# Zeroing of the two padding columns of the shared x1 buffer, which is allocated once as fp32r and once as fp32

A Trainium2 kernel in raw Bass, reviewed for correctness before it was run.

## The reference

~~~python
import numpy as np
import jax
import jax.numpy as jnp
def _softmax(x, axis=-1):
    return jax.nn.softmax(x, axis=axis)
def _gelu(x):
    return jax.nn.gelu(x, approximate=True)
def _silu(x):
    return jax.nn.silu(x)
def _sigmoid(x):
    return jax.nn.sigmoid(x)
def _layernorm(x, axis=-1, eps=1e-05):
    m = jnp.mean(x, axis=axis, keepdims=True)
    v = jnp.var(x, axis=axis, keepdims=True)
    return (x - m) / jnp.sqrt(v + eps)
def _scatter_add(tgt, idx, src, axis=0):
    return tgt.at[idx].add(src)
def _segment_sum(src, seg, n):
    return jax.ops.segment_sum(src, seg, n)
kernel_name = 'mk_seq_postln_d2_jaxref_r8_92897b'
def setup_inputs(seed: int=0):
    np.random.seed(seed)
    _w = jnp.asarray
    def _L0_attn_setup():
        import jax, jax.numpy as jnp
        import numpy as np
        EPS = 0.0001
        def mp_normalize(x, axis):
            red = int(np.prod([x.shape[a] for a in axis])) if isinstance(axis, (list, tuple)) else x.shape[axis]
            w = jnp.sqrt(jnp.sum(jnp.square(x.astype(jnp.float32)), axis=axis, keepdims=True))
            w = EPS + w / np.sqrt(red)
            return x / w.astype(x.dtype)
        def mp_linear(x, w, gain):
            fan_in = w.shape[1]
            wn = mp_normalize(w.astype(jnp.float32), axis=(1,)) * (gain / np.sqrt(fan_in))
            return jnp.einsum('bse,oe->bso', x, wn.astype(x.dtype))
        def attention(query, gain, w_q, w_k, w_v, w_o, num_heads=16, attn_balance=0.5):
            B, S, E = query.shape
            hd = E // num_heads
            res = query
            q = mp_linear(query, w_q, gain).reshape(B, S, num_heads, hd).transpose(0, 2, 1, 3)
            k = mp_linear(query, w_k, gain).reshape(B, S, num_heads, hd).transpose(0, 2, 1, 3)
            v = mp_linear(query, w_v, gain).reshape(B, S, num_heads, hd).transpose(0, 2, 1, 3)
            q = mp_normalize(q, axis=(3,))
            k = mp_normalize(k, axis=(3,))
            scores = jnp.einsum('bnsh,bnsk->bnhk', q, k / np.sqrt(S))
            attn = jax.nn.softmax(scores, axis=3)
            o = jnp.einsum('bnhk,bnsk->bnsh', attn, v)
            o = o.transpose(0, 2, 1, 3).reshape(B, S, E)
            out = mp_linear(o, w_o, gain)
            t = attn_balance
            return (res * (1.0 - t) + out * t) / np.sqrt((1 - t) ** 2 + t ** 2)
        key = jax.random.key(seed)
        ks = jax.random.split(key, 5)
        B, S, E = (4, 512, 128)
        return {'query': jax.random.normal(ks[0], (B, S, E), dtype=jnp.float32), 'gain': jnp.float32(1.0), 'w_q': jax.random.normal(ks[1], (E, E), dtype=jnp.float32), 'w_k': jax.random.normal(ks[2], (E, E), dtype=jnp.float32), 'w_v': jax.random.normal(ks[3], (E, E), dtype=jnp.float32), 'w_o': jax.random.normal(ks[4], (E, E), dtype=jnp.float32)}
    _L0_attn_in = _L0_attn_setup()
    def _L0_ffn_setup():
        import jax, jax.numpy as jnp
        import numpy as np
        DIM = 128
        def _reference_tuple_inner(x, W_r, W_k, W_v, mu_r, mu_k):
            B, T, C = x.shape
            x_prev = jnp.concatenate([jnp.zeros((B, 1, C), x.dtype), x[:, :-1, :]], axis=1)
            xr = mu_r * x + (1.0 - mu_r) * x_prev
            xk = mu_k * x + (1.0 - mu_k) * x_prev
            r = jax.nn.sigmoid(jnp.einsum('btc,dc->btd', xr, W_r))
            k = jnp.einsum('btc,dc->btd', xk, W_k)
            k_act = jnp.square(jax.nn.relu(k))
            out = r * jnp.einsum('btc,dc->btd', k_act, W_v)
            new_state = x[:, -1, :]
            return (out, new_state)
        key = jax.random.key(seed)
        ks = jax.random.split(key, 6)
        B, T, C = (8, 256, DIM)
        x = jax.random.normal(ks[0], (B, T, C), dtype=jnp.float32)
        s = 1.0 / np.sqrt(C)
        W_r = jax.random.uniform(ks[1], (C, C), jnp.float32, -s, s)
        W_k = jax.random.uniform(ks[2], (C, C), jnp.float32, -s, s)
        W_v = jax.random.uniform(ks[3], (C, C), jnp.float32, -s, s)
        mu_r = jax.random.uniform(ks[4], (C,), jnp.float32)
        mu_k = jax.random.uniform(ks[5], (C,), jnp.float32)
        return {'x': x, 'W_r': W_r, 'W_k': W_k, 'W_v': W_v, 'mu_r': mu_r, 'mu_k': mu_k}
    _L0_ffn_in = _L0_ffn_setup()
    def _L1_attn_setup():
        import jax, jax.numpy as jnp
        import numpy as np
        B_SZ, L, D, N, H = (2, 256, 128, 16, 128)
        def celu(x):
            return jnp.where(x > 0, x, jnp.expm1(x))
        def _reference_tuple_inner(x, W1, b1, W2, b2, W3, b3, Wl1, bl1, Wl2, bl2, Wf1, bf1, Wf2, bf2, state_init, A):
            b = x.shape[0]
            lifted = jnp.tanh(jax.nn.relu(x @ Wl1 + bl1) @ Wl2 + bl2)
            combined = jnp.concatenate([x, lifted], axis=-1)
            x_trans = jax.nn.relu(combined @ Wf1 + bf1) @ Wf2 + bf2
            h_prev = jnp.broadcast_to(state_init, (b,) + state_init.shape[1:])
            Bm = x_trans @ W2 + b2
            Cm = x_trans @ W3 + b3
            delta = jax.nn.softplus(x_trans @ W1 + b1)
            dB = delta[..., :, None] * Bm[..., None, :]
            dA = jnp.exp(-celu(delta[..., :, None] * A[None, None]))
            h_new = dA * h_prev[:, None] + x_trans[..., None] * dB
            output = jnp.einsum('bln,bldn->bld', Cm, h_new)
            last_h_state = h_new[:, -1]
            return (output, last_h_state)
        key = jax.random.key(seed)
        ks = jax.random.split(key, 16)
        s = lambda fan_in: 1.0 / np.sqrt(fan_in)
        inp = {'x': jax.random.normal(ks[0], (B_SZ, L, D), jnp.float32), 'W1': jax.random.normal(ks[1], (D, D), jnp.float32) * s(D), 'b1': jnp.zeros((D,), jnp.float32), 'W2': jax.random.normal(ks[2], (D, N), jnp.float32) * s(D), 'b2': jnp.zeros((N,), jnp.float32), 'W3': jax.random.normal(ks[3], (D, N), jnp.float32) * s(D), 'b3': jnp.zeros((N,), jnp.float32), 'Wl1': jax.random.normal(ks[4], (D, H), jnp.float32) * s(D), 'bl1': jnp.zeros((H,), jnp.float32), 'Wl2': jax.random.normal(ks[5], (H, D), jnp.float32) * s(H), 'bl2': jnp.zeros((D,), jnp.float32), 'Wf1': jax.random.normal(ks[6], (2 * D, H), jnp.float32) * s(2 * D), 'bf1': jnp.zeros((H,), jnp.float32), 'Wf2': jax.random.normal(ks[7], (H, D), jnp.float32) * s(H), 'bf2': jnp.zeros((D,), jnp.float32), 'state_init': jnp.zeros((1, D, N), jnp.float32), 'A': jax.random.normal(ks[8], (D, N), jnp.float32) * np.sqrt(2.0 / N)}
        return inp
    _L1_attn_in = _L1_attn_setup()
    def _L1_ffn_setup():
        import jax, jax.numpy as jnp
        import numpy as np
        D_IN, D_HID = (128, 512)
        def _ternary(key, shape):
            return jax.random.randint(key, shape, -1, 2).astype(jnp.float32)
        def _tlin(x, w, s):
            return jnp.einsum('bsi,oi->bso', x, w) * s
        key = jax.random.key(seed)
        ks = jax.random.split(key, 12)
        inv = lambda fan: 1.0 / np.sqrt(fan).astype(np.float32)
        return {'x': jax.random.normal(ks[0], (4, 256, D_IN), dtype=jnp.float32), 'w1_w': _ternary(ks[1], (D_HID, D_IN)), 'w1_s': jax.random.uniform(ks[2], (D_HID,), dtype=jnp.float32) * inv(D_IN), 'w2_w': _ternary(ks[3], (D_HID, D_IN)), 'w2_s': jax.random.uniform(ks[4], (D_HID,), dtype=jnp.float32) * inv(D_IN), 'h1_w': _ternary(ks[5], (D_HID, D_HID)), 'h1_s': jax.random.uniform(ks[6], (D_HID,), dtype=jnp.float32) * inv(D_HID), 'h2_w': _ternary(ks[7], (D_HID, D_HID)), 'h2_s': jax.random.uniform(ks[8], (D_HID,), dtype=jnp.float32) * inv(D_HID), 'w3_w': _ternary(ks[9], (D_IN, D_HID)), 'w3_s': jax.random.uniform(ks[10], (D_IN,), dtype=jnp.float32) * inv(D_HID)}
    _L1_ffn_in = _L1_ffn_setup()
    _d = {'L0_attn_query': _L0_attn_in['query'], 'L0_attn_gain': _L0_attn_in['gain'], 'L0_attn_w_q': _L0_attn_in['w_q'], 'L0_attn_w_k': _L0_attn_in['w_k'], 'L0_attn_w_v': _L0_attn_in['w_v'], 'L0_attn_w_o': _L0_attn_in['w_o'], 'L0_ffn_W_r': _L0_ffn_in['W_r'], 'L0_ffn_W_k': _L0_ffn_in['W_k'], 'L0_ffn_W_v': _L0_ffn_in['W_v'], 'L0_ffn_mu_r': _L0_ffn_in['mu_r'], 'L0_ffn_mu_k': _L0_ffn_in['mu_k'], 'L1_attn_W1': _L1_attn_in['W1'], 'L1_attn_b1': _L1_attn_in['b1'], 'L1_attn_W2': _L1_attn_in['W2'], 'L1_attn_b2': _L1_attn_in['b2'], 'L1_attn_W3': _L1_attn_in['W3'], 'L1_attn_b3': _L1_attn_in['b3'], 'L1_attn_Wl1': _L1_attn_in['Wl1'], 'L1_attn_bl1': _L1_attn_in['bl1'], 'L1_attn_Wl2': _L1_attn_in['Wl2'], 'L1_attn_bl2': _L1_attn_in['bl2'], 'L1_attn_Wf1': _L1_attn_in['Wf1'], 'L1_attn_bf1': _L1_attn_in['bf1'], 'L1_attn_Wf2': _L1_attn_in['Wf2'], 'L1_attn_bf2': _L1_attn_in['bf2'], 'L1_attn_state_init': _L1_attn_in['state_init'], 'L1_attn_A': _L1_attn_in['A'], 'L1_ffn_w1_w': _L1_ffn_in['w1_w'], 'L1_ffn_w1_s': _L1_ffn_in['w1_s'], 'L1_ffn_w2_w': _L1_ffn_in['w2_w'], 'L1_ffn_w2_s': _L1_ffn_in['w2_s'], 'L1_ffn_h1_w': _L1_ffn_in['h1_w'], 'L1_ffn_h1_s': _L1_ffn_in['h1_s'], 'L1_ffn_h2_w': _L1_ffn_in['h2_w'], 'L1_ffn_h2_s': _L1_ffn_in['h2_s'], 'L1_ffn_w3_w': _L1_ffn_in['w3_w'], 'L1_ffn_w3_s': _L1_ffn_in['w3_s']}
    _x0 = _d['L0_attn_query']
    _d['L0_attn_query'] = jax.random.normal(jax.random.fold_in(jax.random.key(seed), 1), (1, 2048, 128), dtype=_x0.dtype)
    del _x0
    return _d
def reference(L0_attn_query, L0_attn_gain, L0_attn_w_q, L0_attn_w_k, L0_attn_w_v, L0_attn_w_o, L0_ffn_W_r, L0_ffn_W_k, L0_ffn_W_v, L0_ffn_mu_r, L0_ffn_mu_k, L1_attn_W1, L1_attn_b1, L1_attn_W2, L1_attn_b2, L1_attn_W3, L1_attn_b3, L1_attn_Wl1, L1_attn_bl1, L1_attn_Wl2, L1_attn_bl2, L1_attn_Wf1, L1_attn_bf1, L1_attn_Wf2, L1_attn_bf2, L1_attn_state_init, L1_attn_A, L1_ffn_w1_w, L1_ffn_w1_s, L1_ffn_w2_w, L1_ffn_w2_s, L1_ffn_h1_w, L1_ffn_h1_s, L1_ffn_h2_w, L1_ffn_h2_s, L1_ffn_w3_w, L1_ffn_w3_s):
    def _L0_attn_ref(query, gain, w_q, w_k, w_v, w_o):
        import jax, jax.numpy as jnp
        import numpy as np
        EPS = 0.0001
        def mp_normalize(x, axis):
            red = int(np.prod([x.shape[a] for a in axis])) if isinstance(axis, (list, tuple)) else x.shape[axis]
            w = jnp.sqrt(jnp.sum(jnp.square(x.astype(jnp.float32)), axis=axis, keepdims=True))
            w = EPS + w / np.sqrt(red)
            return x / w.astype(x.dtype)
        def mp_linear(x, w, gain):
            fan_in = w.shape[1]
            wn = mp_normalize(w.astype(jnp.float32), axis=(1,)) * (gain / np.sqrt(fan_in))
            return jnp.einsum('bse,oe->bso', x, wn.astype(x.dtype))
        def attention(query, gain, w_q, w_k, w_v, w_o, num_heads=16, attn_balance=0.5):
            B, S, E = query.shape
            hd = E // num_heads
            res = query
            q = mp_linear(query, w_q, gain).reshape(B, S, num_heads, hd).transpose(0, 2, 1, 3)
            k = mp_linear(query, w_k, gain).reshape(B, S, num_heads, hd).transpose(0, 2, 1, 3)
            v = mp_linear(query, w_v, gain).reshape(B, S, num_heads, hd).transpose(0, 2, 1, 3)
            q = mp_normalize(q, axis=(3,))
            k = mp_normalize(k, axis=(3,))
            scores = jnp.einsum('bnsh,bnsk->bnhk', q, k / np.sqrt(S))
            attn = jax.nn.softmax(scores, axis=3)
            o = jnp.einsum('bnhk,bnsk->bnsh', attn, v)
            o = o.transpose(0, 2, 1, 3).reshape(B, S, E)
            out = mp_linear(o, w_o, gain)
            t = attn_balance
            return (res * (1.0 - t) + out * t) / np.sqrt((1 - t) ** 2 + t ** 2)
        return attention(query, gain, w_q, w_k, w_v, w_o)
    def _L0_ffn_ref(x, W_r, W_k, W_v, mu_r, mu_k):
        import jax, jax.numpy as jnp
        import numpy as np
        DIM = 128
        def _reference_tuple_inner(x, W_r, W_k, W_v, mu_r, mu_k):
            B, T, C = x.shape
            x_prev = jnp.concatenate([jnp.zeros((B, 1, C), x.dtype), x[:, :-1, :]], axis=1)
            xr = mu_r * x + (1.0 - mu_r) * x_prev
            xk = mu_k * x + (1.0 - mu_k) * x_prev
            r = jax.nn.sigmoid(jnp.einsum('btc,dc->btd', xr, W_r))
            k = jnp.einsum('btc,dc->btd', xk, W_k)
            k_act = jnp.square(jax.nn.relu(k))
            out = r * jnp.einsum('btc,dc->btd', k_act, W_v)
            new_state = x[:, -1, :]
            return (out, new_state)
        return _reference_tuple_inner(x, W_r, W_k, W_v, mu_r, mu_k)[0]
    def _L1_attn_ref(x, W1, b1, W2, b2, W3, b3, Wl1, bl1, Wl2, bl2, Wf1, bf1, Wf2, bf2, state_init, A):
        import jax, jax.numpy as jnp
        import numpy as np
        B_SZ, L, D, N, H = (2, 256, 128, 16, 128)
        def celu(x):
            return jnp.where(x > 0, x, jnp.expm1(x))
        def _reference_tuple_inner(x, W1, b1, W2, b2, W3, b3, Wl1, bl1, Wl2, bl2, Wf1, bf1, Wf2, bf2, state_init, A):
            b = x.shape[0]
            lifted = jnp.tanh(jax.nn.relu(x @ Wl1 + bl1) @ Wl2 + bl2)
            combined = jnp.concatenate([x, lifted], axis=-1)
            x_trans = jax.nn.relu(combined @ Wf1 + bf1) @ Wf2 + bf2
            h_prev = jnp.broadcast_to(state_init, (b,) + state_init.shape[1:])
            Bm = x_trans @ W2 + b2
            Cm = x_trans @ W3 + b3
            delta = jax.nn.softplus(x_trans @ W1 + b1)
            dB = delta[..., :, None] * Bm[..., None, :]
            dA = jnp.exp(-celu(delta[..., :, None] * A[None, None]))
            h_new = dA * h_prev[:, None] + x_trans[..., None] * dB
            output = jnp.einsum('bln,bldn->bld', Cm, h_new)
            last_h_state = h_new[:, -1]
            return (output, last_h_state)
        return _reference_tuple_inner(x, W1, b1, W2, b2, W3, b3, Wl1, bl1, Wl2, bl2, Wf1, bf1, Wf2, bf2, state_init, A)[0]
    def _L1_ffn_ref(x, w1_w, w1_s, w2_w, w2_s, h1_w, h1_s, h2_w, h2_s, w3_w, w3_s):
        import jax, jax.numpy as jnp
        import numpy as np
        D_IN, D_HID = (128, 512)
        def _ternary(key, shape):
            return jax.random.randint(key, shape, -1, 2).astype(jnp.float32)
        def _tlin(x, w, s):
            return jnp.einsum('bsi,oi->bso', x, w) * s
        h = jax.nn.silu(_tlin(x, w1_w, w1_s)) * _tlin(x, w2_w, w2_s)
        h = jax.nn.gelu(_tlin(h, h1_w, h1_s), approximate=False)
        h = jax.nn.gelu(_tlin(h, h2_w, h2_s), approximate=False)
        return _tlin(h, w3_w, w3_s)
    x = L0_attn_query
    x = _layernorm(x + _L0_attn_ref(x, L0_attn_gain, L0_attn_w_q, L0_attn_w_k, L0_attn_w_v, L0_attn_w_o), axis=-1)
    x = _layernorm(x + _L0_ffn_ref(x, L0_ffn_W_r, L0_ffn_W_k, L0_ffn_W_v, L0_ffn_mu_r, L0_ffn_mu_k), axis=-1)
    x = _layernorm(x + _L1_attn_ref(x, L1_attn_W1, L1_attn_b1, L1_attn_W2, L1_attn_b2, L1_attn_W3, L1_attn_b3, L1_attn_Wl1, L1_attn_bl1, L1_attn_Wl2, L1_attn_bl2, L1_attn_Wf1, L1_attn_bf1, L1_attn_Wf2, L1_attn_bf2, L1_attn_state_init, L1_attn_A), axis=-1)
    x = _layernorm(x + _L1_ffn_ref(x, L1_ffn_w1_w, L1_ffn_w1_s, L1_ffn_w2_w, L1_ffn_w2_s, L1_ffn_h1_w, L1_ffn_h1_s, L1_ffn_h2_w, L1_ffn_h2_s, L1_ffn_w3_w, L1_ffn_w3_s), axis=-1)
    return x
_drawn_inputs = setup_inputs
def setup_inputs(seed=0):
    import zlib
    import numpy as np
    out = dict(_drawn_inputs(seed))
    spreads = {'L1_attn_b1': (0.0, 0.1),
     'L1_attn_b2': (0.0, 0.1),
     'L1_attn_b3': (0.0, 0.1),
     'L1_attn_bl1': (0.0, 0.1),
     'L1_attn_bl2': (0.0, 0.1),
     'L1_attn_bf1': (0.0, 0.1),
     'L1_attn_bf2': (0.0, 0.1),
     'L1_attn_state_init': (0.0, 0.1)}
    factors = {'L0_ffn_mu_r': 5.19,
     'L1_ffn_w1_w': 8.0,
     'L1_ffn_w1_s': 8.0,
     'L1_ffn_w2_w': 8.0,
     'L1_ffn_w2_s': 8.0,
     'L1_ffn_h1_w': 8.0,
     'L1_ffn_h1_s': 8.0,
     'L1_ffn_h2_w': 8.0,
     'L1_ffn_h2_s': 8.0,
     'L1_ffn_w3_w': 8.0,
     'L1_ffn_w3_s': 8.0}
    for name, (base, spread) in spreads.items():
        noise = np.random.default_rng([zlib.crc32(name.encode()), seed]).standard_normal(out[name].shape)
        drawn = base * np.exp(spread * noise) if base else spread * noise
        out[name] = jnp.asarray(drawn.astype(out[name].dtype))
    for name, factor in factors.items():
        out[name] = (out[name] * factor).astype(out[name].dtype)
    return out
~~~

## The kernel before

This version read memory that it had not written, or went out of bounds:

~~~text
RuntimeError: Attempt to read data for sbuf tensor x1r_f32_52 (id: 50) accessed memory that's potentially conflicting with
  - x1r (line 38, 
~~~

Parts that the change does not touch are left out, as marked.

~~~python
from contextlib import ExitStack
import numpy as np
import concourse.bass as bass
from concourse import mybir
F32 = mybir.dt.float32
F32R = mybir.dt.float32r
ALU = mybir.AluOpType
ACT = mybir.ActivationFunctionType
AX = mybir.AxisListType
P = 128
CH = 512
HEADS = 16
HD = P // HEADS
NS = 16
GN = 2
NG = NS // GN
EPS_MP = 1e-4
EPS_LN = 1e-5
LN_EXP = "natural_log_exp_and_others"
MU_R, MU_K, BL1, BL2, BF1, BF2, B1, S3, S1, S2, SH1, SH2, B23 = 0, 1, 2, 3, 4, 5, 6, 7, 8, 12, 16, 20, 24
A_COL = 25
GAIN_COL = A_COL + NS
NSMALL = GAIN_COL + 1
def build(nc, t, out):
    x_d = t["x"]
    out_d = out.rearrange("a (n p) c -> (a p) n c", p=P)
    T = x_d.shape[1]
    NCH = T // CH
    NT = T // P
    TPC = CH // P
    HID = t["w_mlp"].shape[2]
    KH = HID // P
# ... lines 33 to 35 left out
    with ctx:
        def sb(name, shape, dt=F32):
            return ctx.enter_context(nc.sbuf_tensor(name, shape, dt))
        def sem(name):
            return ctx.enter_context(nc.semaphore(name))
        ps = ctx.enter_context(nc.psum_tensor("ps", [P, 8, CH], F32))
# ... lines 42 to 74 left out
        NFILL = (nfill + 3) // 4
        LOW_SPANS = ((0, 4), (4, 6), (6, 8), (8, 11))
        NLOW = len(LOW_SPANS)
# ... lines 78 to 91 left out
        lr, l_f32 = sb_and_f32("lr", T)
        x1r, x1_f32 = sb_and_f32("x1r", T + 2)
        xr = sb("xr", [P, 2, T], F32R)
        bx1, bs1, bs2, bs3, bx2, bxt, bdl = [sb(n, [P, T]) for n in ("bx1", "bs1", "bs2", "bs3", "bx2", "bxt", "bdl")]
# ... lines 96 to 99 left out
        FILL = T // HID
        slot = [xr[:, :, :].rearrange("p s (k n) -> p s k n", k=KH),
                x1r[:, :, 2:].rearrange("p s (k n) -> p s k n", k=KH),
                tr[:, :, :].rearrange("p s (k n) -> p s k n", k=KH)]
        vbuf = [b.rearrange("p (k n) -> p k n", k=GN)
                for b in (bx1[:, :], bx2[:, :], bs2[:, :], x1_f32[:, 0, 2:], x1_f32[:, 1, 2:],
                          bs1[:, :], bs3[:, :])]
        NB = len(vbuf)
# ... lines 108 to 110 left out
        D_BANK = (4, 5, 6, 7)
        DELTA_BANK, SUM_BANK = 4, 6
# ... lines 113 to 118 left out
        ld_wa, ld_vec, ld_w0, ld_w1, ld_h0, stored = [
            sem(n) for n in ("ld_wa", "ld_vec", "ld_w0", "ld_w1", "ld_h0", "stored")]
        pads, ident_ok, mask_ok, consts = [sem(n) for n in ("pads", "ident_ok", "mask_ok", "consts")]
        wnorm_ok, wo_step, ws_ok, wT_mm, wqk_hi, wqk_lo, woT_ok = [
            sem(n) for n in ("wnorm_ok", "wo_step", "ws_ok", "wT_mm", "wqk_hi",
# ... lines 124 to 158 left out
        def cs(c):
            return slice(c * CH, (c + 1) * CH)
        def full(b):
            return b.bitcast(F32)
        def mm3(dst, w, xs, start=True, stop=True):
# ... lines 164 to 177 left out
        SOFTPLUS_TOP = 30.0
# ... lines 179 to 183 left out
        NE = NG * NCH // 2
        POOL_ADDS = tuple(e for e in range(NE - 1) if e % 2 == 0 or e > 2)
        def adds_up_to(e):
            return sum(a <= e for a in POOL_ADDS)
        NORM_GROUPS = ((0, NCH), (NCH, NCH + 2), (NCH + 2, 2 * NCH))
        def fill_span(j):
            return j * FILL, min((j + 1) * FILL, nfill)
        PAIR = 6 * KH
        RING_BANKS = (4, 5, 2, 3, 0, 1)
        RING = len(RING_BANKS)
        OUT_BANK = 6
        VAR_BANK = (4, 5, 6, 7)
        FLAG_BANK = 0
# ... lines 197 to 240 left out
        def _(pool):
# ... lines 242 to 262 left out
            pool.wait_ge(h0f_ok, 1)
            g.tensor_copy(h0T[0:64, :], full(h0hi[0:64, :])).then_inc(h0f_ok, 1)
            pool.wait_ge(h0f_ok, 2)
            g.tensor_tensor(h0T[64:96, :], h0T[64:96, :], full(h0hi[64:96, :]), ALU.subtract).then_inc(h0f_ok, 1)
            pool.wait_ge(h0f_ok, 3)
            f0, f1 = fill_span(0)
# ... lines 269 to 272 left out
            def c_parts(c):
                pool.wait_ge(c_full, c + 1)
                g.tensor_copy(tr[0:96, 0, cs(c)], bs3[0:96, cs(c)]).then_inc(c_hi, 1)
                pool.wait_ge(c_hi, c + 1)
                g.tensor_tensor(tr[32:64, 0, cs(c)], bs3[32:64, cs(c)], full(tr[32:64, 0, cs(c)]),
                                ALU.subtract).then_inc(c_lo, 1)
                pool.wait_ge(c_lo, c + 1)
# ... lines 280 to 327 left out
            for i in range(NCH // 2):
                for stage in range(3):
                    for k in range(2):
                        for o in range(KH):
# ... lines 332 to 335 left out
                            sl = slot[(2 * stage + k) % 3]
                            g.tensor_tensor(sl[:, 1, o, :], hbuf[k][:, o, :], full(sl[:, 0, o, :]),
                                            ALU.subtract).then_inc(m_lo_p, 1)
        @block.scalar
        def _(act):
# ... lines 341 to 373 left out
            act.wait_ge(smax_ok, 1)
            a.activation(prob[:, :], sm[:, :], ACT.Exp, bias=smax[:, :], accum_out=ssum[:, :]).then_inc(exp_ok, 1)
            state_weights(9, 11)
            act.wait_ge(u_mm, 1)
            a.activation(u_sb[:, :], ps[:, 1, 0:P], ACT.Copy).then_inc(u_ok, 1)
            act.wait_ge(ld_w1, 16)
            a.activation(w1[:, :, 0, :], w1raw[:, :, :], ACT.Copy).then_inc(w1_hi, 1)
            def fill_high(f0, f1):
                act.wait_ge(ld_f[f0 // FILL], 16)
                a.activation(wf[:, f0:f1, 0, :], wf_raw[:, f0:f1, :], ACT.Copy).then_inc(fill_hi, 1)
            fill_high(*fill_span(1))
            def low_magnitude(j):
                f0, f1 = LOW_SPANS[j]
                act.wait_ge(fill_lo, f1)
                if j:
                    act.wait_ge(low_ok, j)
                a.activation(magnitudes[:, 0:(f1 - f0) * HID].rearrange("p (f c) -> p f c", c=HID),
                             full(wf[:, f0:f1, 1, :]), ACT.Abs, accum_out=low_max[:, j:j + 1]).then_inc(low_ok, 1)
            def square(mm_sem, sq_sem, c):
                act.wait_ge(mm_sem, c + 1)
                a.activation(bs1[:, cs(c)], ps[:, 4 + c, :], ACT.Square).then_inc(sq_sem, 1)
            def rstd_of(var_sem, ln_sem, rs_sem, c):
                act.wait_ge(var_sem, c + 1)
                a.activation(bs2[:, cs(c)], ps[:, c, :], ACT.Ln, bias=eps_ln[:, :]).then_inc(ln_sem, 1)
                act.wait_ge(ln_sem, c + 1)
                a.activation(bs2[:, cs(c)], bs2[:, cs(c)], ACT.Exp, scale=-0.5).then_inc(rs_sem, 1)
            square(y1_mm, y1_sq, 0)
            for c in range(NCH):
                if c + 1 < NCH:
                    square(y1_mm, y1_sq, c + 1)
                rstd_of(y1_var, y1_ln, y1_rs, c)
            def receptance(c):
                act.wait_ge(rec_mm, c + 1)
                act.wait_ge(y1_var, c + 1)
                a.activation(bs1[:, cs(c)], ps[:, c, :], ACT.Tanh, scale=0.5).then_inc(th_ok, 1)
            def key_relu(c):
                act.wait_ge(key_mm, c + 1)
                a.activation(bs2[:, cs(c)], ps[:, 4 + c, :], ACT.Relu).then_inc(relu_ok, 1)
            def key_square(c):
                act.wait_ge(relu_ok, c + 1)
                a.activation(bs3[:, cs(c)], bs2[:, cs(c)], ACT.Square).then_inc(k2_ok, 1)
            def layer1(c):
                act.wait_ge(l1_mm, c + 1)
                a.activation(bs1[:, cs(c)], ps[:, 4 + c, :], ACT.Relu, bias=vec[:, BL1:BL1 + 1]).then_inc(l1_ok, 1)
            def layer2(c):
                act.wait_ge(l2_mm, c + 1)
                a.activation(bs3[:, cs(c)], ps[:, c, :], ACT.Tanh, bias=vec[:, BL2:BL2 + 1]).then_inc(l2_ok, 1)
            def fusion(c):
                act.wait_ge(f1_mm, c + 1)
                a.activation(bs1[:, cs(c)], ps[:, 4 + c, :], ACT.Relu, bias=vec[:, BF1:BF1 + 1]).then_inc(f1_ok, 1)
            def log_exp(c, count=1):
                s = slice(c * CH, (c + count) * CH)
                act.wait_ge(d_min, c + count)
                a.activation(bs1[:, s], bs1[:, s], ACT.Exp).then_inc(d_exp, count)
            def log_ln(c, count=1):
                s = slice(c * CH, (c + count) * CH)
                act.wait_ge(d_exp, c + count)
                a.activation(bs1[:, s], bs1[:, s], ACT.Ln, bias=1.0).then_inc(d_ln, count)
            act.preload_act_table(ACT.Tanh)
            receptance(0)
            key_relu(0)
            key_relu(1)
            key_square(0)
            receptance(1)
            key_square(1)
            low_magnitude(0)
            receptance(2)
            key_relu(2)
            key_relu(3)
            key_square(2)
            key_square(3)
            receptance(3)
            square(y2_mm, y2_sq, 0)
            square(y2_mm, y2_sq, 1)
            act.preload_act_table_set(LN_EXP)
            rstd_of(y2_var, y2_ln, y2_rs, 0)
            square(y2_mm, y2_sq, 2)
            rstd_of(y2_var, y2_ln, y2_rs, 1)
            fill_high(2 * FILL, 2 * FILL + 1)
            square(y2_mm, y2_sq, 3)
            rstd_of(y2_var, y2_ln, y2_rs, 2)
            layer1(0)
            rstd_of(y2_var, y2_ln, y2_rs, 3)
            layer1(1)
            act.preload_act_table(ACT.Tanh)
            layer2(0)
            layer2(1)
            layer1(2)
            low_magnitude(1)
            fusion(0)
            fill_high(2 * FILL + 1, 2 * FILL + 2)
            fusion(1)
            layer1(3)
            low_magnitude(2)
            layer2(2)
            layer2(3)
            act.preload_act_table_set(LN_EXP)
            def c_copy(c, count=1):
                act.wait_ge(c_mm, c + count)
                s = slice(c * CH, (c + count) * CH)
                a.activation(bs3[0:96, s].rearrange("p (k n) -> p k n", n=CH), ps[0:96, c:c + count, :],
                             ACT.Identity, bias=vec[0:96, B23:B23 + 1]).then_inc(c_full, count)
            def state_t(e):
                if e == 0:
                    act.wait_ge(d_ok, 2)
                if e == 5:
                    act.wait_ge(d_ok, NCH)
                if e == 6:
                    act.wait_ge(c_lo, NCH)
                if e >= NB:
                    act.wait_ge(e_sum, 2 * (e - NB + 1))
                for j, n in enumerate(group_states(e)):
                    a.activation(vbuf[e % NB][:, j, :], bdl[:, pair_tokens(e)], ACT.Exp,
                                 scale=amin[:, n:n + 1]).then_inc(e_t, 1)
            def state_da(e):
                on_pool = (e + 1) * GN - v_by_dve(e)
                act.wait_ge(e_v, v_by_dve(e))
                if on_pool:
                    act.wait_ge(e_vp, on_pool)
                a.activation(vbuf[e % NB][:, :, :], vbuf[e % NB][:, :, :], ACT.Exp, scale=-1.0, bias=1.0).then_inc(e_da, 1)
            def y3_square(c):
                act.wait_ge(e_sum, 2 * NG * (c // 2 + 1) - 1 + c % 2)
                a.activation(bdl[:, cs(c)], ps[:, SUM_BANK + c % 2, :], ACT.Square).then_inc(y3_sq, 1)
            def y3_log(c):
                act.wait_ge(y3_var, c + 1)
                a.activation(bdl[:, cs(c)], ps[:, VAR_BANK[c], :], ACT.Ln, bias=eps_ln[:, :]).then_inc(y3_ln, 1)
            def y3_rstd(c):
                act.wait_ge(y3_ln, c + 1)
                a.activation(bdl[:, cs(c)], bdl[:, cs(c)], ACT.Exp, scale=-0.5).then_inc(y3_rs, 1)
            log_exp(0)
            fill_high(2 * FILL + 2, 2 * FILL + 3)
            log_ln(0)
            log_exp(1)
            c_copy(0)
            log_ln(1)
            c_copy(1)
            act.wait_ge(a_ok, 2)
            fusion(2)
            state_t(0)
            state_t(1)
            fusion(3)
            c_copy(2)
            low_magnitude(3)
            c_copy(3)
            state_t(2)
            log_exp(2)
            log_ln(2)
            state_da(0)
            log_exp(3)
            log_ln(3)
            state_t(3)
            state_da(1)
            for e in range(2, NE):
                if e + 2 < NE:
                    state_t(e + 2)
                if e == NE - 1:
                    y3_log(0)
                    y3_log(1)
                    y3_rstd(0)
                state_da(e)
                if e == NG + 2:
                    y3_square(0)
                    y3_square(1)
            y3_rstd(1)
            act.preload_act_table(ACT.Silu)
            def norm_sd(i, k):
                act.wait_ge(o_mv, 2 * i + k + 1)
                a.activation(rstd[:, k, :], mv[:, k, :, 1], ACT.Sqrt, scale=1.0 / P, bias=eps_ln[:, :]).then_inc(o_sd, 1)
            act.wait_ge(e_sum, 2 * (NG + 2))
            for i in range(NCH // 2):
                for stage, s in ((0, S1), (1, SH1), (2, SH2)):
                    if i == 0 and stage == 1:
                        for c in (2, 3):
                            y3_log(c)
                            y3_rstd(c)
                    for k in range(2):
                        if i == 0 and stage == 0 and k == 1:
                            act.wait_ge(e_sum, 2 * (NE - 3))
                            y3_square(2)
                            y3_square(3)
                        for o in range(KH):
                            n = mtile(i, stage, k, o)
                            act.wait_ge(mlp_mm, n + 1)
                            if n >= 2 * KH:
                                wait_low(act, n - 2 * KH)
                            a.activation(hbuf[k][:, o, :], ring(mbank(i, stage, k, o)),
                                         ACT.Gelu if stage else ACT.Silu,
                                         scale=vec[:, s + o:s + o + 1]).then_inc(m_act, 1)
                    if i > 0 and stage == 0:
                        norm_sd(i - 1, 0)
                        norm_sd(i - 1, 1)
            act.preload_act_table(ACT.Sqrt)
            norm_sd(NCH // 2 - 1, 0)
            norm_sd(NCH // 2 - 1, 1)
        @block.vector
        def _(dve):
            v = nc.vector
            v.memset(ones[:, :], 1.0 / P).then_inc(o_ok, 1)
            dve.wait_ge(o_ok, 1)
            v.memset(ones_n[:, :], 1.0).then_inc(consts, 1)
            v.memset(full(x1r[:, :, 0:2]), 0.0).then_inc(consts, 1)
            v.memset(eps_ln[:, :], EPS_LN).then_inc(consts, 1)
            dve.wait_ge(ident_ok, 1)
            v.tensor_scalar(centre[:, :], ident[:, :], 1.0 / P, None, ALU.subtract).then_inc(consts, 1)
            dve.wait_ge(consts, 4)
            v.tensor_copy(centre_r[:, :], centre[:, :]).then_inc(consts, 1)
            v.tensor_scalar(res_centre[:, :], centre[:, :], float(res_gain), None, ALU.mult).then_inc(consts, 1)
            def x_high(c):
                dve.wait_ge(ld_x[c], 16)
                v.tensor_copy(xr[:, 0, cs(c)], bx2[:, cs(c)]).then_inc(x_hi, 1)
            def x_low(c):
                dve.wait_ge(x_hi, c + 1)
                v.tensor_tensor(xr[:, 1, cs(c)], bx2[:, cs(c)], full(xr[:, 0, cs(c)]), ALU.subtract).then_inc(x_lo, 1)
            dve.wait_ge(wnorm_ok, 5)
            v.tensor_scalar(wnorm[:, :], wnorm[:, :], float(np.sqrt(P) * EPS_MP), None, ALU.add).then_inc(wnorm_ok, 1)
            dve.wait_ge(wnorm_ok, 6)
            v.reciprocal(wnorm[:, :], wnorm[:, :]).then_inc(wnorm_ok, 1)
            dve.wait_ge(wnorm_ok, 7)
            dve.wait_ge(ld_vec, 16)
            v.tensor_scalar(wnorm[:, :], wnorm[:, :], gain, None, ALU.mult).then_inc(wnorm_ok, 1)
            dve.wait_ge(wnorm_ok, 8)
            for i in range(4):
                v.tensor_scalar(wa[:, i, :], wa[:, i, :], wnorm[:, i:i + 1], None, ALU.mult).then_inc(ws_ok, 1)
            x_high(0)
            x_low(0)
            dve.wait_ge(wqk_hi, 1)
            v.tensor_tensor(wqk[:, 1, :], ps[:, 7, 0:2 * P], full(wqk[:, 0, :]), ALU.subtract).then_inc(wqk_lo, 1)
            for c in range(1, NCH):
                x_high(c)
                x_low(c)
            def centre_output_weights():
                dve.wait_ge(woT_ok, 1)
                v.tensor_reduce(mrow[:, :], woT[:, :], AX.X, ALU.add).then_inc(wo_step, 1)
                dve.wait_ge(wo_step, 1)
                v.tensor_scalar(mrow[:, :], mrow[:, :], 1.0 / P, None, ALU.mult).then_inc(wo_step, 1)
                dve.wait_ge(wo_step, 2)
                v.tensor_scalar(woT[:, :], woT[:, :], mrow[:, :], None, ALU.subtract).then_inc(wo_step, 1)
            def head_norms(h):
                s = slice(*NORM_GROUPS[h])
                dve.wait_ge(nrm_ok, h + 1)
                v.tensor_scalar(ss[:, s], ss[:, s], EPS_MP, None, ALU.add).then_inc(nrm_step, 1)
                dve.wait_ge(nrm_step, 3 * h + 1)
                v.tensor_tensor(qkrec[:, s], ss[:, s, :, 0, :], ss[:, s, :, 1, :], ALU.mult).then_inc(nrm_step, 1)
                dve.wait_ge(nrm_step, 3 * h + 2)
                v.reciprocal(qkrec[:, s], qkrec[:, s]).then_inc(nrm_step, 1)
            def normalise_q(h):
                s = slice(2 * h, 2 * h + 2)
                n = slice(4 * h, 4 * h + 4)
                dve.wait_ge(nrm_step, 3 * max(1, h))
                if h == 1:
                    dve.wait_ge(idle_mm, 3)
                dve.wait_ge(k_ok, 2 * h + 2)
                qh = ps[:, s, :].rearrange("p b (t w c) -> p (b t) w c", t=2, w=2)[:, :, 0, :]
                r = qkrec[:, s].rearrange("p a b (h e) -> p (a b) h e", e=1).broadcast_to([P, 4, HEADS, HD])
                v.tensor_tensor(q_sb[:, n, :].rearrange("p n (h e) -> p n h e", e=HD),
                                qh.rearrange("p n (h e) -> p n h e", e=HD), r, ALU.mult).then_inc(qn_ok, 1)
            for p in range(2 * NCH):
                dve.wait_ge(sq_ok, p + 1)
                v.tensor_reduce(ss[:, p].rearrange("p a b h -> p (a b h)"),
                                sq[:, p % 2, :].rearrange("p (g e) -> p g e", e=HD), AX.X, ALU.add).then_inc(ss_ok, 1)
                if p == 1:
                    centre_output_weights()
                if p == NCH + 1:
                    head_norms(0)
                if p == NCH + 2:
                    normalise_q(0)
            normalise_q(1)
            head_norms(1)
            normalise_q(2)
            head_norms(2)
            normalise_q(3)
            def fill_low(f):
                if f < FILL:
                    dve.wait_ge(fill_hi0, f + 1)
                else:
                    dve.wait_ge(fill_hi, max(1, f - 2 * FILL + 2))
                v.tensor_tensor(wf[:, f, 1, :], wf_raw[:, f, :], full(wf[:, f, 0, :]),
                                ALU.subtract).then_inc(fill_lo, 1)
            fill_low(0)
            dve.wait_ge(sc_mm, 1)
            dve.wait_ge(mask_ok, 2)
            v.scalar_tensor_tensor(sm[:, :], ps[:, 0, 0:P], float(1.0 / np.sqrt(T)), mask[:, :], ALU.mult,
                                   ALU.add).then_inc(sm_ok, 1)
            dve.wait_ge(sm_ok, 1)
            v.tensor_reduce(smax[:, :], sm[:, :], AX.X, ALU.max, negate=True).then_inc(smax_ok, 1)
            dve.wait_ge(exp_ok, 1)
            v.reciprocal(srec[:, :], ssum[:, :]).then_inc(srec_ok, 1)
            dve.wait_ge(srec_ok, 1)
            v.tensor_scalar(prob[:, :], prob[:, :], srec[:, :], None, ALU.mult).then_inc(prob_ok, 1)
            dve.wait_ge(m_mm, 1)
            dve.wait_ge(consts, 6)
            v.scalar_tensor_tensor(mix[:, :], ps[:, 2, 0:P], float(out_gain), res_centre[:, :], ALU.mult,
                                   ALU.add).then_inc(mix_ok, 1)
            dve.wait_ge(mix_ok, 1)
            v.tensor_copy(mixr[:, 0, :], mix[:, :]).then_inc(mix_ok, 1)
            dve.wait_ge(mix_ok, 2)
            v.tensor_tensor(mixr[:, 1, :], mix[:, :], full(mixr[:, 0, :]), ALU.subtract).then_inc(mix_ok, 1)
            dve.wait_ge(w1_hi, 1)
            v.tensor_tensor(w1[:, :, 1, :], w1raw[:, :, :], full(w1[:, :, 0, :]), ALU.subtract).then_inc(w1_lo, 1)
            v.tensor_scalar(amin[:, :], amat[:, :], 0.0, None, ALU.min).then_inc(a_ok, 1)
            v.tensor_scalar(amax[:, :], amat[:, :], 0.0, None, ALU.max).then_inc(a_ok, 1)
            for f in range(1, 5):
                fill_low(f)
            def state_weights(n0, n1):
                for n in range(n0, n1):
                    v.tensor_scalar(h0sel[:, n, :], h0T[:, :], one_state[:, n:n + 1], None, ALU.mult).then_inc(h0sel_dve, 1)
            def split(full_sem, hi_sem, lo_sem, full_buf, dst, c):
                hi, lo = dst(c)
                dve.wait_ge(full_sem, c + 1)
                v.tensor_copy(hi, full_buf[:, cs(c)]).then_inc(hi_sem, 1)
                dve.wait_ge(hi_sem, c + 1)
                v.tensor_tensor(lo, full_buf[:, cs(c)], full(hi), ALU.subtract).then_inc(lo_sem, 1)
            def shifted(i, c, shift):
                return x1_f32[:, i, c * CH + shift:(c + 1) * CH + shift]
            def first_input(c):
                dve.wait_ge(y1_rs, c + 1)
                v.tensor_tensor(shifted(0, c, 2), ps[:, 4 + c, :], bs2[:, cs(c)], ALU.mult).then_inc(x1_ok, 1)
            def token_step(c):
                dve.wait_ge(x1_ok, c + 1)
                v.tensor_tensor(bx2[:, cs(c)], shifted(0, c, 2), shifted(0, c, 1), ALU.subtract).then_inc(step_ok, 1)
            def token_mix(c, mu, dst):
                dve.wait_ge(step_ok, c + 1)
                v.scalar_tensor_tensor(dst, bx2[:, cs(c)], vec[:, mu:mu + 1], shifted(0, c, 1), ALU.mult,
                                       ALU.add).then_inc(mixed, 1)
            def mixes(c):
                token_mix(c, MU_K, bx1[:, cs(c)])
                token_mix(c, MU_R, shifted(1, c, 2))
            first_input(0)
            token_step(0)
            mixes(0)
            first_input(1)
            first_input(2)
            token_step(1)
            mixes(1)
            first_input(3)
            token_step(2)
            mixes(2)
            token_step(3)
            mixes(3)
            def transformed(c):
                dve.wait_ge(xt_mm, c + 1)
                v.tensor_scalar(bxt[:, cs(c)], ps[:, c, :], vec[:, BF2:BF2 + 1], None, ALU.add).then_inc(xt_ok, 1)
            def gate(c):
                dve.wait_ge(v_mm, c + 1)
                dve.wait_ge(th_ok, c + 1)
                v.scalar_tensor_tensor(bs1[:, cs(c)], bs1[:, cs(c)], 1.0, ps[:, c, :], ALU.add,
                                       ALU.mult).then_inc(p_ok, 1)
                dve.wait_ge(p_ok, c + 1)
                v.scalar_tensor_tensor(bs3[:, cs(c)], bs1[:, cs(c)], 0.5, shifted(0, c, 2), ALU.mult,
                                       ALU.add).then_inc(y2_ok, 1)
            def second_input(c):
                dve.wait_ge(y2_rs, c + 1)
                v.tensor_tensor(bx2[:, cs(c)], ps[:, 4 + c, :], bs2[:, cs(c)], ALU.mult).then_inc(x2_ok, 1)
                split(x2_ok, x2_hi, x2_lo, bx2, lambda c: parts(xr, c), c)
            gate(0)
            gate(1)
            state_weights(11, 12)
            gate(2)
            gate(3)
            state_weights(12, 14)
            second_input(0)
            second_input(1)
            fill_low(5)
            second_input(2)
            fill_low(6)
            fill_low(7)
            second_input(3)
            def bounded(c):
                dve.wait_ge(d_mm, c + 1)
                v.tensor_scalar(bs1[:, cs(c)], ps[:, D_BANK[c], :], vec[:, B1:B1 + 1], SOFTPLUS_TOP, ALU.add,
                                ALU.min).then_inc(d_min, 1)
            def step_size(c):
                dve.wait_ge(d_ln, c + 1)
                v.scalar_tensor_tensor(bdl[:, cs(c)], ps[:, D_BANK[c], :], vec[:, B1:B1 + 1], bs1[:, cs(c)],
                                       ALU.add, ALU.max).then_inc(d_ok, 1)
            def c_times_b(c):
                dve.wait_ge(c_full, c + 1)
                v.scalar_tensor_tensor(products[:, cs(c)], ps[96:128, c, :], vec[96:128, B23:B23 + 1],
                                       bs3[0:32, cs(c)], ALU.add, ALU.mult).then_inc(bc_ok, 1)
            def weighted(c):
                dve.wait_ge(bc_mm, c + 1)
                v.tensor_tensor(bxt[:, cs(c)], bxt[:, cs(c)], ps[:, c, :], ALU.mult).then_inc(w_ok, 1)
            def state_v(e, group=range(GN)):
                for j in group:
                    n = group_states(e)[j]
                    if not v_on_pool(e, j):
                        dve.wait_ge(e_t, GN * e + j + 1)
                        tile = vbuf[e % NB][:, j, :].rearrange("p (k n) -> p k n", n=CH)
                        v.scalar_tensor_tensor(tile, delta_ps, amax[:, n:n + 1], tile, ALU.mult,
                                               ALU.add).then_inc(e_v, 1)
            def state_p_second(e):
                dve.wait_ge(e_da, e + 1)
                dve.wait_ge(e_ch1, e + 1)
                half = vbuf[e % NB][:, 1, :].rearrange("p (k n) -> p k n", n=CH)
                v.tensor_tensor(half, half, ps[:, 2:4, :], ALU.mult).then_inc(e_p1, 1)
            def state_p_first(e):
                dve.wait_ge(e_ch0, e + 1)
                half = vbuf[e % NB][:, 0, :].rearrange("p (k n) -> p k n", n=CH)
                v.tensor_tensor(half, half, ps[:, 0:2, :], ALU.mult).then_inc(e_p, 1)
            def state_p(e):
                state_p_second(e)
# ... lines 775 to 834 left out
            def mlp_tiles(i, stage, k):
# ... lines 836 to 842 left out
                for o in range(KH):
# ... lines 844 to 852 left out
                    if low_on_dve(n):
                        dve.wait_ge(m_hi, n + 1)
                        v.tensor_tensor(sl[:, 1, o, :], hbuf[k][:, o, :], full(sl[:, 0, o, :]),
                                        ALU.subtract).then_inc(m_lo_v, 1)
            def residual(i, k):
# ... lines 858 to 911 left out
        def _(pe):
# ... lines 913 to 958 left out
            pe.wait_ge(mix_ok, 3)
            pe.wait_ge(consts, 6)
            pe.wait_ge(o_ok, 1)
            y1(0)
# ... lines 963 to 969 left out
            def receptance(c):
                pe.wait_ge(mixed, 2 * c + 2)
                m.matmul(ps[:, c, :], w0raw[:, 0, :], x1_f32[:, 1, c * CH + 2:(c + 1) * CH + 2], start=True,
                         stop=True).then_inc(rec_mm, 1)
            def value(c):
# ... lines 975 to 1260 left out
def kernel(**inputs):
# ... lines 1262 to 1267 left out
    for name, a in layout({k: _np.asarray(a) for k, a in inputs.items()}).items():
        a = _np.ascontiguousarray(a)
        arrays[f"in_{name}_dram"] = a
        tensors[name] = nc.dram_tensor(f"in_{name}_dram", a.shape, _mybir.dt.from_np(a.dtype),
                                       kind="ExternalInput").ap()
    shape = inputs["L0_attn_query"].shape
    out = nc.dram_tensor("out_0_dram", tuple(shape), _mybir.dt.float32, kind="ExternalOutput").ap()
# ... lines 1275 to 1278 left out
~~~

## The change

One piece of SBUF is declared as two tensors. `x1r` (fp32r) holds the high and low parts for the MLP slots, and `x1_f32` (fp32) holds the token-mix data and two state buffers. The two leading columns hold the zero previous token for the RWKV shift, and they are read only as fp32. The version clears those columns through `x1_f32`, so the bytes that `shifted(0, c, 1)` reads are written and read under the same tensor.

~~~diff
--- before.py
+++ after.py
@@ -570,9 +570,9 @@
             v = nc.vector
             v.memset(ones[:, :], 1.0 / P).then_inc(o_ok, 1)
             dve.wait_ge(o_ok, 1)
             v.memset(ones_n[:, :], 1.0).then_inc(consts, 1)
-            v.memset(full(x1r[:, :, 0:2]), 0.0).then_inc(consts, 1)
+            v.memset(x1_f32[:, :, 0:2], 0.0).then_inc(consts, 1)
             v.memset(eps_ln[:, :], EPS_LN).then_inc(consts, 1)
             dve.wait_ge(ident_ok, 1)
             v.tensor_scalar(centre[:, :], ident[:, :], 1.0 / P, None, ALU.subtract).then_inc(consts, 1)
             dve.wait_ge(consts, 4)
~~~

## The check

The check is the build for the chip, then a run in the instruction-level simulator with its race detector on. The run must end, and the outputs must be finite and agree with the reference within bounds. The ways it can end:

A. it passes
B. a data race: two accesses to the same memory (SBUF, PSUM or DRAM) that nothing orders, a PSUM bank conflict among them
C. a semaphore race: a wait that different increments can meet, or an increment or clear that is not ordered with a wait and can change what the wait sees
D. deadlock or hang: instructions wait on each other for ever, whether the build finds the cycle, the simulator stops, or the run times out
E. NaN or inf turns up in an output or on the way
F. wrong values: finite, but they differ from the reference by more than the check allows
G. a read of memory that was never written or still holds another tile's data, or an access out of bounds
H. the build refuses the kernel: no space, an operand or instruction that the hardware rules do not allow, or a check of the builder such as low-precision accumulation
I. the chip stops the program with an error

## The review, before the run

**What failed before.** The first read of `x1_f32` is `token_step(0)`, which takes `shifted(0, 0, 1)`, columns 1 to 512. Columns 2 to 512 were written by `first_input(0)` through `x1_f32`. Column 1 was last written by `v.memset(full(x1r[:, :, 0:2]), 0.0)`, so that byte range belonged to `x1r`. This matches the message, which names `x1r` as the conflicting tensor of a read of `x1r_f32`.

**The new line.** `v.memset(x1_f32[:, :, 0:2], 0.0)` covers the same 128 × 2 × 2 words. The view is three-dimensional, as `x1_f32[:, 0, 2:]` and `x1_f32[:, i, ...]` elsewhere confirm. The dtype is fp32 and the engine is the same. The instruction still increments `consts` once.

**Other readers of columns 0 and 1.** Slot 1 is `x1r[:, :, 2:]`, so the MLP never touches the pads. The vector buffers use `x1_f32[:, 0, 2:]` and `x1_f32[:, 1, 2:]`. Only chunk 0 with shift 1 reads column 1. No visible line reads the pads through `x1r`.

**Order of memset and reader.** Both run on VectorE, where the Trainium skill's VectorE page says program order alone does not make a read after write safe. `dve.wait_ge(consts, 4)` closes this. The increments are `ones_n`, the pad, `eps_ln` and `centre`, exactly four. Increments five and six are issued after that wait, so they cannot stand in for the pad. PE's wait for six still matches.

**Ownership in columns 2 and up.**
- x1 itself is written by `first_input` and by `token_mix` into `shifted(1, c, 2)`, both through `x1_f32`. It is read through `x1_f32` by `token_step`, `token_mix`, `gate` and the receptance matmul. Safe.
- State buffers 3 and 4 are filled by `state_t`, two halves of 1024 columns that cover all 2048, before `state_v`, `state_da` and `state_p_*` read them. An earlier owner does not matter. Safe.
- In the MLP, Pool's low part goes to `sl[:, 1, o, :]` and reads `full(sl[:, 0, o, :])`, a bitcast of `x1r`. Writes and reads stay under `x1r`. The VectorE high write and the PE reads are out of view, but should use the same `slot`.

**Reuse in flight.**
- With NB = 7 and NE = 16, buffer 3 serves groups 3 and 10, and buffer 4 serves groups 4 and 11. `state_t(10)` waits for `e_sum` 8, so group 3 is fully summed. `state_t(11)` waits for 10.
- Slot 1 is first used at stage 0, k = 1. Before filling `hbuf[1]`, ScalarE waits for `e_sum` 26 and then for 31 and 32 inside `y3_square(2)` and `y3_square(3)`. Groups 10 and 11 are finished, and the slot writes depend on `hbuf[1]`.
- Before `state_t(3)`, ScalarE has passed every `rec_mm` and all four `y2_mm` waits. Those should follow the reads in `receptance` and `gate`; the PE side of y2 is hidden.

**Semaphores, banks, space.** No count, bank or allocation changes. The earlier version built and simulated as far as the token shift, so the build and much of the attention half have been exercised.

**Numerics.** The pad is the same zero. The sigmoid by tanh, the clamped softplus and the three-product matmuls are unchanged.

**Least trusted place.** Everything after `token_step(0)` has not been run in this version. The sibling pair `lr, l_f32 = sb_and_f32("lr", T)` has the same two owners, and its uses are out of view. A write through one and a read through the other would give the same refusal. The MLP slots and state pipeline also meet the race detector only now. The visible waits there are consistent, and the pad looks like the one write left under the wrong name.

A 0.66, B 0.08, C 0.03, D 0.03, E 0.02, F 0.05, G 0.10, H 0.02, I 0.01

Forecast: A

## The result

The version passed the check.

## Why

**The two versions shown decide.** They differ in one line. The earlier one stopped with "Attempt to read data for sbuf tensor x1r_f32_52 (id: 50) accessed memory that's potentially conflicting with - x1r". The later one, with `v.memset(x1_f32[:, :, 0:2], 0.0)`, passes. The name under which the pad was written was therefore the whole fault. The bytes zeroed, the value, the engine and the semaphore are the same.

**Where the old read failed.** The message names the two tensors but no instruction. The code makes `token_step(0)` the likely reader: `shifted(0, 0, 1)` is `x1_f32[:, 0, 1:513]`. `first_input(0)` wrote columns 2 to 513 through `x1_f32`, but column 1 had been written only by `v.memset(full(x1r[:, :, 0:2]), 0.0)`. `full` is a bitcast of `x1r`, so it changed the dtype and left the owner as `x1r`.

**What orders the pad.** Writer and reader are both on VectorE, and `dve.wait_ge(consts, 4)` stands between them. The visible increments before it come from `ones_n`, the pad, `eps_ln` and `centre`, which make four. `centre_r` and `res_centre` are issued after the wait and cannot replace the pad's increment. With no other increments in the lines left out, dropping the pad's `.then_inc(consts, 1)` would stop the count at three, and VectorE would wait for ever (not run). Zeroing only `0:1` would leave column 1 unwritten, a read of memory that was never written (not run).

**Columns 2 and up change hands twice.**
- *Token data to state buffers.* Both use `x1_f32`. `first_input` and `token_mix` write the token data. Later `state_t` fills each 1024-column half of a buffer before the visible code reads that half: `state_v` waits for `e_t` at `GN * e + j + 1`. ScalarE has passed `act.wait_ge(rec_mm, c + 1)` for all four chunks by then, so the receptance matmuls are done with half 1. For the last reads of half 0, in `gate`, the order runs through `y2_ok` and PE lines that are left out.
- *State buffers to MLP slot 1.* Here the owner does change, to `x1r`. Buffers 3 and 4 last serve groups 10 and 11 of 16. ScalarE waits for `e_sum` 31 and 32 in `y3_square(2)` and `y3_square(3)` before it fills `hbuf[1]` for the first time, and the first fill of slot 1, at stage 0, comes from `hbuf[1]`; its next, at stage 2, comes from `hbuf[0]`, which ScalarE fills later still. The visible low-part subtraction writes `sl[:, 1, o, :]` and reads `full(sl[:, 0, o, :])`, both `x1r`. Reading slot 1 through `x1_f32` would have brought the same refusal back (not run).

**Reuse within the ring.** With `NB` = 7, `state_t(10)` waits for `e_sum` 8 and `state_t(11)` for 10, so groups 3 and 4 have been summed before their buffers are overwritten. A bound one group too small would allow the overwrite while the last sum still reads (not run).

**What the pass closes.** The sibling pair `lr, l_f32`, the state pipeline and the MLP ran without refusal or race, and the outputs were within the check's bounds.

**What the evidence does not settle.** No run shows which instruction made the failing read. The body of `sb_and_f32` is left out, so that the two names share one piece of memory rests on the message and the names. How much slack the hidden PE waits leave is also not shown.

## On a chip

Nothing shown was run on a chip. The refusal concerned which tensor name owned the bytes, and the code would put the same zeros in place either way, so the pass says nothing new about the pad there. One open point is ScalarE accuracy: the Trainium skill's page "ScalarE: Activation LUTs" says `Exp` and `Sqrt` are table fits with real error, and no run shown compares the kernel's result on silicon with the reference.

## The review in hindsight

The forecast was right. The deciding step was to follow the one column that `first_input` does not write: "Column 1 was last written by `v.memset(full(x1r[:, :, 0:2]), 0.0)`, so that byte range belonged to `x1r`." That explained the old message. The search for any reader of the pads through `x1r`, with slot 1 starting at column 2, then showed no visible line to which moving the write would shift the conflict.

The second useful step was counting `consts` to exactly four ahead of the wait, with the fifth and sixth increments behind it.

The doubt over `lr` and `l_f32` and over the later stages was fair, since those uses were out of view. It was held to about a tenth for G and did not displace the forecast. The statement that much of the attention half had been exercised was an inference from where the old run stopped; the pass shows that those stages run, not how far the old run got. One small imprecision: `state_v` waits half by half, so it may read half 0 of a state buffer before `state_t` has filled half 1. The order still holds within each half.

## What to carry to other kernels

When one piece of SBUF is declared as two tensors, list for each column range the tensor of its last write and the tensor of each read. Pads and edge columns need their own row, because the main writer skips them. A bitcast view keeps the owner of the tensor it was taken from, so matching the dtype is not enough. When such a write is moved to the other name, check that nobody reads that range under the old one and that the semaphore count is unchanged.
